# A change to a kernel

A Trainium2 kernel in Tile for eight cores. Each change is traced through the code before it is run; then its result is given, and at the end why.

## The reference

~~~python
import numpy as np
import jax
import jax.numpy as jnp
def _softmax(x, axis=-1):
    return jax.nn.softmax(x, axis=axis)
def _gelu(x):
    return jax.nn.gelu(x, approximate=True)
def _silu(x):
    return jax.nn.silu(x)
def _sigmoid(x):
    return jax.nn.sigmoid(x)
def _layernorm(x, axis=-1, eps=1e-5):
    m = jnp.mean(x, axis=axis, keepdims=True)
    v = jnp.var(x, axis=axis, keepdims=True)
    return (x - m) / jnp.sqrt(v + eps)
def _scatter_add(tgt, idx, src, axis=0):
    return tgt.at[idx].add(src)
def _segment_sum(src, seg, n):
    return jax.ops.segment_sum(src, seg, n)
kernel_name = 'mk_conv_seq_d1_conv_nchw256_4bc06a'
def setup_float32(seed: int = 0):
    np.random.seed(seed)
    _w = jnp.asarray
    def _rec_inputs():
        import jax
        import jax.numpy as jnp
        _gk = jax.random.key(0)
        x = 7.22e-05 + 1 * jax.random.normal(jax.random.fold_in(_gk, 1), (32, 256, 32, 32), jnp.float32)
        return x
    x = _rec_inputs()
    def _L0_conv_setup():
        import jax, jax.numpy as jnp
        import numpy as np
        T_FRAME = 8
        BN_EPS = 1e-05
        def _conv1x1(x_flat, w, b):
            return jnp.einsum('oc,ncp->nop', w, x_flat) + b[None, :, None]
        key = jax.random.key(0)
        ks = jax.random.split(key, 9)
        N, C, H, W = (32, 256, 32, 32)
        scale = 1.0 / np.sqrt(C)
        return {'x': jax.random.normal(ks[0], (N, C, H, W), dtype=jnp.float32), 'w1': jax.random.normal(ks[1], (C, C), dtype=jnp.float32) * scale, 'b1': jax.random.normal(ks[2], (C,), dtype=jnp.float32) * 0.01, 'w2': jax.random.normal(ks[3], (C, C), dtype=jnp.float32) * scale, 'b2': jax.random.normal(ks[4], (C,), dtype=jnp.float32) * 0.01, 'w0': jax.random.normal(ks[5], (C, C), dtype=jnp.float32) * scale, 'b0': jax.random.normal(ks[6], (C,), dtype=jnp.float32) * 0.01, 'gamma': jax.random.normal(ks[7], (C,), dtype=jnp.float32) * 0.1 + 1.0, 'beta': jax.random.normal(ks[8], (C,), dtype=jnp.float32) * 0.01}
    _L0_conv_all = _L0_conv_setup()
    _L0_conv_in = {k: v for k, v in _L0_conv_all.items() if k in ('w1', 'b1', 'w2', 'b2', 'w0', 'b0', 'gamma', 'beta', )}
    del _L0_conv_all
    return {
        "x": x,
        "L0_conv_w1": _L0_conv_in["w1"],
        "L0_conv_b1": _L0_conv_in["b1"],
        "L0_conv_w2": _L0_conv_in["w2"],
        "L0_conv_b2": _L0_conv_in["b2"],
        "L0_conv_w0": _L0_conv_in["w0"],
        "L0_conv_b0": _L0_conv_in["b0"],
        "L0_conv_gamma": _L0_conv_in["gamma"],
        "L0_conv_beta": _L0_conv_in["beta"],
    }
def reference_float32(x, L0_conv_w1, L0_conv_b1, L0_conv_w2, L0_conv_b2, L0_conv_w0, L0_conv_b0, L0_conv_gamma, L0_conv_beta):
    import jax
    import jax.numpy as jnp
    def _L0_conv_ref(x, w1, b1, w2, b2, w0, b0, gamma, beta):
        import jax, jax.numpy as jnp
        import numpy as np
        T_FRAME = 8
        BN_EPS = 1e-05
        def _conv1x1(x_flat, w, b):
            return jnp.einsum('oc,ncp->nop', w, x_flat) + b[None, :, None]
        N, C, H, W = x.shape
        T = T_FRAME
        V = N // T
        xv = x.reshape(V, T, C, H, W)
        x1 = jnp.concatenate([xv[:, :1], xv[:, :-1]], axis=1)
        x2 = jnp.concatenate([x1[:, :1], x1[:, :-1]], axis=1)
        HW = H * W
        xf = x.reshape(N, C, HW)
        x1f = x1.reshape(N, C, HW)
        x2f = x2.reshape(N, C, HW)
        phi1 = _conv1x1(x1f, w1, b1)
        phi2 = _conv1x1(x2f, w2, b2)
        phi0 = _conv1x1(xf, w0, b0)
        scores = jnp.einsum('nca,ncb->nab', phi1, phi2) * C ** (-0.5)
        attn = jax.nn.softmax(scores, axis=2)
        out = jnp.einsum('ntg,ncg->nct', attn, phi0)
        out = out.reshape(N, C, H, W)
        mean = jnp.mean(out, axis=(0, 2, 3), keepdims=True)
        var = jnp.var(out, axis=(0, 2, 3), keepdims=True)
        out = (out - mean) * jax.lax.rsqrt(var + BN_EPS)
        out = out * gamma[None, :, None, None] + beta[None, :, None, None]
        return x + out
    def _gn(v, G=32, eps=1e-5):
        B_, C_, H_, W_ = v.shape
        g = v.reshape(B_, G, C_ // G, H_, W_)
        m = jnp.mean(g, axis=(2, 3, 4), keepdims=True)
        s = jnp.var(g, axis=(2, 3, 4), keepdims=True)
        return ((g - m) / jnp.sqrt(s + eps)).reshape(v.shape)
    def _ln_c(v, eps=1e-6):
        m = jnp.mean(v, axis=1, keepdims=True)
        s = jnp.var(v, axis=1, keepdims=True)
        return (v - m) / jnp.sqrt(s + eps)
    def _ln_t(v, eps=1e-5):
        m = jnp.mean(v, axis=-1, keepdims=True)
        s = jnp.var(v, axis=-1, keepdims=True)
        return (v - m) / jnp.sqrt(s + eps)
    def _to_tokens(v):
        B_, C_, H_, W_ = v.shape
        return v.reshape(B_, C_, H_ * W_).transpose(0, 2, 1)
    def _from_tokens(t, like):
        B_, C_, H_, W_ = like.shape
        return t.transpose(0, 2, 1).reshape(B_, C_, H_, W_)
    x = _L0_conv_ref(x, L0_conv_w1, L0_conv_b1, L0_conv_w2, L0_conv_b2, L0_conv_w0, L0_conv_b0, L0_conv_gamma, L0_conv_beta)
    return x
_drawn_inputs = setup_float32
def setup_float32(seed=0):
    import zlib
    import numpy as np
    out = dict(_drawn_inputs(seed))
    spreads = {}
    factors = {'L0_conv_b1': 8.0, 'L0_conv_b2': 8.0, 'L0_conv_b0': 8.0, 'L0_conv_beta': 8.0}
    for name, (base, spread) in spreads.items():
        noise = np.random.default_rng([zlib.crc32(name.encode()), seed]).standard_normal(out[name].shape)
        drawn = base * np.exp(spread * noise) if base else spread * noise
        out[name] = jnp.asarray(drawn.astype(out[name].dtype))
    for name, factor in factors.items():
        out[name] = (out[name] * factor).astype(out[name].dtype)
    return out
def setup_inputs():
    return {k: jnp.asarray(v).astype(jnp.bfloat16) for k, v in setup_float32(0).items()}
def reference(**inputs):
    out = reference_float32(**{k: v.astype(jnp.float32) for k, v in inputs.items()})
    return jax.tree.map(lambda v: v.astype(jnp.bfloat16), out)
~~~

## The kernel

This version passes the check below.

~~~python
import contextlib
from concourse import bass, mybir
from concourse.libnrt import PhysicalAddress, logical_to_physical_core_id
from concourse.kernels.custom_comms.operand import get_peer_info
from concourse.masks import make_identity
BF = mybir.dt.bfloat16
F32 = mybir.dt.float32
F32R = mybir.dt.float32r
ET = mybir.EngineType
ACT = mybir.ActivationFunctionType
ALU = mybir.AluOpType
AX = mybir.AxisListType
P = 128
T = 8
NTOT = 32 * 1024
EPS = 1e-5
GROUP = [list(range(8))]
def input_shard_spec():
    return {"x": (("core_a", "core_b"), None, None, None)}
def route_to_rank0(arm):
    lg0 = arm.logical - arm.logical % 8
    p0 = PhysicalAddress.from_phys(
        logical_to_physical_core_id(lg0, arm.node_id_4, trn_type="TRN2"), node_id=arm.node_id_4)
    return get_peer_info(arm.pa, p0)
def kernel(tc, ins, outs):
    nc = tc.nc
    with contextlib.ExitStack() as es:
        es.enter_context(tc.manual_schedule(engines={ET.PE, ET.Activation, ET.DVE, ET.SP}))
        body(tc, nc, ins, outs, es)
def body(tc, nc, ins, outs, es):
    out = outs[0]
    x = ins["x"]
    pid = nc.sync.partition_id()
    h = pid % 2
    xv = x.rearrange("f (c p) y z -> f p c (y z)", p=P)
    keep = es.enter_context(tc.sbuf_pool(name="keep", bufs=1))
    ps = es.enter_context(tc.psum_pool(name="ps", bufs=1))
    psx = [tc.psum_pool(name="ps0", bufs=1)]
    psx.append(psx[0].__enter__())
    def S_tile(name):
        return ps.tile([P, 2, 512], F32, name=name, tag="S", bufs=2)
    def S3_tile(name):
        return psx[1].tile([P, 2, 512], F32, name=name, tag="S3", bufs=1)
    def u_tile(name, dt=F32, n=512):
        return ps.tile([P, n], dt, name=name, tag="u", bufs=2)
    def x_tile(name, n=512):
        return psx[1].tile([P, n], F32, name=name, tag="x", bufs=2)
    w1 = keep.tile([P, 2, 256], BF, name="w1")
    w2 = keep.tile([P, 2, 256], BF, name="w2")
    w0 = keep.tile([P, 2, 256], BF, name="w0")
    xin = keep.tile([P, 2, T, 1024], BF, name="xin")
    vb = keep.tile([2, P], BF, name="vb")
    vecs = keep.tile([4, P], BF, name="vecs")
    def load_x(f):
        nc.sync.dma_start(out=xin[:, :, f, 0:512], in_=xv[f][:, :, bass.ds(h * 512, 512)])
        nc.sync.dma_start(out=xin[:, :, f, 512:1024], in_=xv[f][:, :, bass.ds(512 - h * 512, 512)])
    def row(nm):
        return ins[nm].rearrange("(o p) -> o p", p=P)
    nc.scalar.dma_start(out=w1[:], in_=ins["L0_conv_w1"].rearrange("(o p) c -> p o c", p=P))
    nc.gpsimd.dma_start(out=w2[:], in_=ins["L0_conv_w2"].rearrange("(o p) c -> p o c", p=P))
    load_x(0)
    nc.sync.dma_start(out=w0[:], in_=ins["L0_conv_w0"].rearrange("(o p) c -> p o c", p=P))
    nc.scalar.dma_start(out=vb[:], in_=row("L0_conv_b1"))
    nc.gpsimd.dma_start(out=vecs[0:2, :], in_=row("L0_conv_gamma"))
    nc.gpsimd.dma_start(out=vecs[2:4, :], in_=row("L0_conv_beta"))
    ident = keep.tile([P, P], BF, name="ident")
    make_identity(nc, ident[:])
    junk = keep.tile([P, 512], BF, name="junk")
    nc.vector.memset(junk[:], 0.0)
    warm = S3_tile("warm")
    def warm_pe(n):
        for _ in range(n):
            nc.tensor.matmul(warm[:, 0, :], lhsT=junk[:, 0:P], rhs=junk[:], start=True, stop=True)
    warm_pe(6)
    z = keep.tile([P, T, 2, 512], BF, name="z")
    stat = keep.tile([P, 4, T], F32, name="stat")
    pkt = keep.tile([P, 2, 4], F32, name="pkt")
    nmax = keep.tile([P, 28], F32, name="nmax")
    Lsum = keep.tile([P, 28], F32, name="Lsum")
    Rall = keep.tile([P, 28], F32, name="Rall")
    p1 = tc.sbuf_pool(name="p1", bufs=1)
    p1e = p1.__enter__()
    pe = tc.sbuf_pool(name="pE", bufs=4)
    pE = pe.__enter__()
    xT = p1e.tile([P, T, 8, 256], BF, name="xT")
    nhalf = keep.tile([P, 2], F32, name="nhalf")
    nc.gpsimd.memset(nhalf[:], -0.5)
    def tr_x(f):
        for c in range(2):
            nc.sync.dma_start_transpose(out=xT[:, f, :, c * P:(c + 1) * P], in_=xin[:, c, f, :])
    load_x(1)
    tr_x(0)
    load_x(2)
    tr_x(1)
    m_sb = keep.tile([P, 2, 256], BF, name="m_sb")
    r_sb = keep.tile([P, 2], F32, name="r_sb")
    w0T = keep.tile([P, 2, 256], BF, name="w0T")
    vcol = keep.tile([P, 4], F32, name="vcol")
    b1c = keep.tile([P, 2], BF, name="b1c")
    attn = [(0, 0)] + [(t - 1, t - 2) for t in range(2, T)]
    a_of = [0, 0] + list(range(1, 7))
    qs, ETs, Us = {}, {}, {}
    late = []
    def do_q(i, banks=None, on_act=False):
        f1 = attn[i][0]
        qs[i] = pE.tile([P, 2, 512], BF, name=f"q{i}", tag="q", bufs=3)
        ETs[i] = pE.tile([P, 8, 512], BF, name=f"ET{i}", tag="ET")
        if banks is None:
            banks = [x_tile(f"qp{i}_{half}")[:] for half in range(2)]
        for half in range(2):
            for kh in range(2):
                nc.tensor.matmul(banks[half], lhsT=m_sb[:, kh, half * P:(half + 1) * P], rhs=xin[:, kh, f1, 0:512],
                                 start=kh == 0, stop=kh == 1)
        if on_act:
            nc.scalar.activation(qs[i][:, 0, :], banks[0], ACT.Identity, bias=r_sb[:, 0:1])
        else:
            nc.vector.tensor_scalar(qs[i][:, 0, :], banks[0], r_sb[:, 0:1], None, ALU.add)
        nc.scalar.activation(qs[i][:, 1, :], banks[1], ACT.Identity, bias=r_sb[:, 1:2])
    def flush():
        while late:
            late.pop(0)()
    def do_S(i, tb, tile=S_tile, on_pool=False):
        f2 = attn[i][1]
        sp = tile(f"sp{i}_{tb}")
        k = i * 4 + tb
        for kh in range(2):
            for n in range(2):
                nc.tensor.matmul(sp[:, n, :], lhsT=qs[i][:, kh, tb * P:(tb + 1) * P],
                                 rhs=xin[:, kh, f2, n * 512:(n + 1) * 512], start=kh == 0, stop=kh == 1)
        nc.vector.tensor_reduce(nmax[:, k:k + 1], sp[:], AX.XY, ALU.max, negate=True)
        flush()
        E = pE.tile([P, 1024], BF, name=f"E{i}_{tb}", tag="E", bufs=8)
        nc.scalar.activation(E[:], sp[:].rearrange("p n t -> p (n t)"), ACT.Exp, bias=nmax[:, k:k + 1],
                             accum_out=Lsum[:, k:k + 1])
        def norm():
            nc.vector.reciprocal(Rall[:, k:k + 1], Lsum[:, k:k + 1])
            if on_pool:
                nc.gpsimd.tensor_scalar(E[:], E[:], Rall[:, k:k + 1], 1.0, ALU.mult, ALU.mult)
            else:
                nc.vector.tensor_scalar(E[:], E[:], Rall[:, k:k + 1], None, ALU.mult)
            nc.sync.dma_start_transpose(out=ETs[i][:, :, tb * P:(tb + 1) * P], in_=E[:])
        late.append(norm)
    ups = {}
    def do_U(f, c, part):
        if part == 0:
            ups[f, c] = u_tile(f"up{f}_{c}")
        if f not in Us:
            Us[f] = keep.tile([P, 2, 512], BF, name=f"U{f}", tag="U", bufs=2)
        up = ups[f, c]
        for j in range(4 * part, 4 * part + 4):
            nc.tensor.matmul(up[:], lhsT=xT[:, f, j, c * P:(c + 1) * P], rhs=ETs[a_of[f]][:, j, :],
                             start=j == 0, stop=j == 7)
        if part == 1:
            nc.vector.tensor_copy(Us[f][:, c, :], up[:])
    squares = []
    def do_Z(f):
        zp = [x_tile(f"zp{f}_{o}") for o in range(2)]
        for o in range(2):
            for c in range(2):
                nc.tensor.matmul(zp[o][:], lhsT=w0T[:, c, o * P:(o + 1) * P], rhs=Us[f][:, c, :],
                                 start=c == 0, stop=c == 1)
        for o in range(2):
            nc.scalar.activation(z[:, f, o, :], zp[o][:], ACT.Identity, accum_out=stat[:, o, f:f + 1])
            squares.append((f, o))
    def square():
        f, o = squares.pop(0)
        sq = keep.tile([P, 512], BF, name=f"sq{f}_{o}", tag="sq", bufs=1)
        nc.scalar.activation(sq[:], z[:, f, o, :], ACT.Square, accum_out=stat[:, 2 + o, f:f + 1])
    vp = u_tile("vp", BF, 1024)
    nc.tensor.transpose(vp[:, 0:2], vb[:], ident[0:2, 0:2])
    nc.vector.tensor_copy(b1c[:], vp[:, 0:2])
    mp = [S_tile(f"mp{mh}") for mh in range(2)]
    for mh in range(2):
        for oh in range(2):
            nc.tensor.matmul(mp[mh][:, 0, 0:256], lhsT=w1[:, oh, mh * P:(mh + 1) * P], rhs=w2[:, oh, :],
                             start=oh == 0, stop=oh == 1)
    nc.vector.tensor_scalar(m_sb[:, 0, :], mp[0][:, 0, 0:256], 1.0 / 16, None, ALU.mult)
    nc.scalar.activation(m_sb[:, 1, :], mp[1][:, 0, 0:256], ACT.Identity, scale=1.0 / 16)
    rp = u_tile("rp")
    for mh in range(2):
        for oh in range(2):
            nc.tensor.matmul(rp[:, mh:mh + 1], lhsT=w2[:, oh, mh * P:(mh + 1) * P], rhs=b1c[:, oh:oh + 1],
                             start=oh == 0, stop=oh == 1)
    nc.vector.tensor_scalar(r_sb[:], rp[:, 0:2], 1.0 / 16, None, ALU.mult)
    do_q(0, [u_tile("q0a")[:], u_tile("q0b")[:]])
    wp = S3_tile("wp")[:, 0, :].bitcast(BF)
    for c in range(2):
        for o in range(2):
            nc.tensor.transpose(wp[:, c * 256 + o * P:c * 256 + (o + 1) * P], w0[:, o, c * P:(c + 1) * P], ident[:])
    nc.tensor.transpose(wp[:, 512:516], vecs[:], ident[0:4, 0:4])
    nc.vector.tensor_copy(w0T[:], wp[:, 0:512].rearrange("p (c o) -> p c o", c=2))
    nc.vector.tensor_copy(vcol[:], wp[:, 512:516])
    do_S(0, 0, S_tile, True)
    do_S(0, 1, S_tile, True)
    do_q(1, [u_tile("q1a")[:], u_tile("q1b")[:]], on_act=True)
    do_S(0, 2, S3_tile, True)
    do_S(0, 3, S_tile)
    do_q(2, [u_tile("q2a")[:], u_tile("q2b")[:]], on_act=True)
    do_S(1, 0, S_tile, True)
    do_S(1, 1, S3_tile, True)
    load_x(3)
    do_S(1, 2, S_tile, True)
    do_S(1, 3, S_tile, True)
    tr_x(2)
    psx[0].__exit__(None, None, None)
    psx[:] = [tc.psum_pool(name="ps1", bufs=1)]
    psx.append(psx[0].__enter__())
    n = 0
    for unit in range(4 * T - 4):
        f, c, part = unit // 4, unit // 2 % 2, unit % 2
        do_U(f, c, part)
        if f > 0 and unit % 4 == 0:
            do_Z(f - 1)
        if unit % 4 == 2 and f < 4:
            do_q(f + 3)
        if n < 20 and unit >= 1.05 * n:
            do_S(2 + n // 4, n % 4)
            n += 1
        else:
            flush()
        if unit % 4 == 0 and f + 3 < T:
            tr_x(f + 3)
        if unit % 4 == 2 and f + 4 < T:
            load_x(f + 4)
        if f > 0 and unit % 4 in (1, 2):
            square()
    fl = T - 1
    Us[fl] = keep.tile([P, 2, 512], BF, name=f"U{fl}", tag="U", bufs=2)
    ul = {}
    rows = [slice(0, 384), slice(384, 512)]
    def U_part(th, c):
        t = rows[th]
        up = ul[th, c] = u_tile(f"upl{th}_{c}", n=t.stop - t.start)
        for j in range(8):
            nc.tensor.matmul(up[:], lhsT=xT[:, fl, j, c * P:(c + 1) * P], rhs=ETs[a_of[fl]][:, j, t],
                             start=j == 0, stop=j == 7)
        nc.vector.tensor_copy(Us[fl][:, c, t], up[:])
    def Z_part(th):
        t = rows[th]
        n = t.stop - t.start
        zp = [x_tile(f"zpl{th}_{o}", n=n) for o in range(2)]
        for c in range(2):
            for o in range(2):
                nc.tensor.matmul(zp[o][:], lhsT=w0T[:, c, o * P:(o + 1) * P], rhs=Us[fl][:, c, t],
                                 start=c == 0, stop=c == 1)
        acc = [stat[:, i, fl:fl + 1] if th == 0 else pkt[:, 1, i:i + 1] for i in range(4)]
        zs = [z[:, fl, o, t] for o in range(2)]
        sq = [keep.tile([P, n], BF, name=f"sql{th}_{o}", tag=f"sql{th}{o}") for o in range(2)]
        nc.scalar.activation(zs[0], zp[0][:], ACT.Identity, accum_out=acc[0])
        nc.vector.tensor_scalar(zs[1], zp[1][:], 1.0, None, ALU.mult, ALU.add, accum_out=acc[1])
        nc.scalar.activation(sq[0][:], zs[0], ACT.Square, accum_out=acc[2])
        nc.vector.scalar_tensor_tensor(sq[1][:], zs[1], 1.0, zs[1], ALU.mult, ALU.mult, accum_out=acc[3])
    U_part(0, 0)
    do_Z(fl - 1)
    U_part(0, 1)
    square()
    square()
    U_part(1, 0)
    Z_part(0)
    U_part(1, 1)
    nc.vector.tensor_reduce(pkt[:, 0, :], stat[:], AX.X, ALU.add)
    pe.__exit__(None, None, None)
    p1.__exit__(None, None, None)
    tail = es.enter_context(tc.sbuf_pool(name="tail", bufs=1))
    recv = [tail.tile([P, T, 2, 512], BF, name=f"recv{r}") for r in range(1, 8)]
    Z_part(1)
    psx[0].__exit__(None, None, None)
    gath = keep.tile([P, 16, 4], F32, name="gath")
    zpool = keep
    zout = z
    ov = out.rearrange("(v t) (h p) y x -> v t p h (y x)", v=4, h=2)
    with tc.collective(replica_groups=GROUP, shared_outs=[gath[:]] + [r[:] for r in recv], sems=T + 2) as cc:
        inc = cc.remote_dma_broadcast_einops(gath[:].rearrange("p (r a) k -> p r (a k)", a=2), pkt[:].rearrange("p a k -> p (a k)"), remote_sem=cc.sems[T + 1], repeat="R p f -> S p R f")
        cc.wait_inc(cc.sems[T + 1], inc, acquire=[gath[:]])
        sm = keep.tile([P, 16], F32, name="sm")
        st, m2, var, rstd, a, b, mg = sm[:, 0:4], *(sm[:, 4 + 2 * i:6 + 2 * i] for i in range(6))
        nc.vector.tensor_reduce(st, gath[:].rearrange("p r k -> p k r"), AX.X, ALU.add)
        nc.vector.scalar_tensor_tensor(m2, st[:, 0:2], 1.0 / (NTOT * NTOT), st[:, 0:2], ALU.mult, ALU.mult)
        nc.vector.scalar_tensor_tensor(var, st[:, 2:4], 1.0 / NTOT, m2, ALU.mult, ALU.subtract)
        nc.vector.tensor_scalar(var, var, 0.0, EPS, ALU.max, ALU.add)
        nc.gpsimd.tensor_tensor(rstd, var, nhalf[:], ALU.pow)
        nc.vector.scalar_tensor_tensor(mg, st[:, 0:2], 1.0 / NTOT, vcol[:, 0:2], ALU.mult, ALU.mult)
        nc.vector.tensor_tensor(mg, mg, rstd, ALU.mult)
        nc.vector.tensor_tensor(b, vcol[:, 2:4], mg, ALU.subtract)
        nc.vector.tensor_tensor(a, rstd, vcol[:, 0:2], ALU.mult)
        def on_dve(zt, f, o):
            nc.vector.tensor_scalar(zt[:, o, :], z[:, f, o, :], a[:, o:o + 1], b[:, o:o + 1], ALU.mult, ALU.add)
        def on_act(zt, f, o):
            nc.scalar.activation(zt[:, o, :], z[:, f, o, :], ACT.Identity, bias=b[:, o:o + 1], scale=a[:, o:o + 1])
        zts = {}
        def scale(f):
            zt = zts[f] = keep.tile([P, 2, 512], BF, name=f"zt{f}", tag="zt", bufs=4)
            on_act(zt, f, 1 if f == 0 else 0)
            if f in (1, 2, 3):
                nc.gpsimd.tensor_scalar(zt[:, 1, :], z[:, f, 1, :], a[:, 1:2], b[:, 1:2], ALU.mult, ALU.add)
            else:
                on_dve(zt, f, 0 if f == 0 else 1)
        def add(f, o=slice(0, 2)):
            nc.vector.tensor_tensor(zout[:, f, o], zts[f][:, o], xin[:, o, f, 0:512], ALU.add)
        scale(0)
        add(0, slice(0, 1))
        scale(1)
        add(0, slice(1, 2))
        for f in range(1, T):
            if f + 1 < T:
                scale(f + 1)
            add(f)
        def sem_of(r, k):
            return cc.sems[0 if r < 4 else T] if k == 0 else cc.sems[k]
        for arm in tc.SwitchCoreId([ET.Pool, ET.SP], n=256):
            r = arm.logical % 8
            if r == 0:
                cc.wait_entry_barrier(synchronizes=[])
                def store(s, k, o=slice(0, 2)):
                    src = zout if s == 0 else recv[s - 1]
                    nc.sync.dma_start(out=ov[s // 2, k][:, o, (s % 2) * 512:(s % 2) * 512 + 512], in_=src[:, k, o])
                store(0, 0, slice(0, 1))
                store(0, 0, slice(1, 2))
                for k in range(1, 5):
                    store(0, k)
                cc.wait_inc(sem_of(1, 0), 16 * 3, acquire=[y[:, 0] for y in recv[0:3]])
                for s in range(1, 4):
                    store(s, 0)
                cc.wait_inc(sem_of(4, 0), 8 * 4, acquire=[y[:, 0] for y in recv[3:]])
                for s in range(4, 8):
                    store(s, 0)
                for k in range(1, T):
                    if k == 1:
                        for own in range(5, T):
                            store(0, own)
                    cc.wait_inc(cc.sems[k], 16 * 3 + 8 * 4, acquire=[y[:, k] for y in recv])
                    for s in range(1, 8):
                        store(s, k)
            else:
                i = route_to_rank0(arm)
                for k in range(T):
                    cc.remote_dma(recv[r - 1][:, k], zout[:, k], remote_sem=sem_of(r, k), pid=i.peer_pid,
                                  routing_id=i.peer_routing_id, dma_engine_mask=i.peer_dma_mask)
~~~

## The check

Each version is built for the chip and then run in the instruction-level simulator with its race detector on. The run must end, and the outputs must be finite and agree with the reference within bounds. A version can fail by a data race, a semaphore race, a deadlock, NaN or inf, wrong values, a read of memory that it has not written, or a refusal by the build. The simulator fills memory that was never written with NaN and refuses most reads of bytes that still belong to an earlier tile. Tile gives a tile its slot at its first write; tiles of one tag take their slots in the order in which the code first writes them, while other ready work may be reordered; a deadlock over slots is found when the kernel is built.

## Change 1, to the kernel above

~~~diff
--- before.py
+++ after.py
@@ -73,8 +73,8 @@
             nc.tensor.matmul(warm[:, 0, :], lhsT=junk[:, 0:P], rhs=junk[:], start=True, stop=True)
     warm_pe(6)
     z = keep.tile([P, T, 2, 512], BF, name="z")
-    stat = keep.tile([P, 4, T], F32, name="stat")
-    pkt = keep.tile([P, 2, 4], F32, name="pkt")
+    stat = keep.tile([P, 4, T - 1], F32, name="stat")
+    pkt = keep.tile([P, 3, 4], F32, name="pkt")
     nmax = keep.tile([P, 28], F32, name="nmax")
     Lsum = keep.tile([P, 28], F32, name="Lsum")
     Rall = keep.tile([P, 28], F32, name="Rall")
@@ -83,8 +83,8 @@
     pe = tc.sbuf_pool(name="pE", bufs=4)
     pE = pe.__enter__()
     xT = p1e.tile([P, T, 8, 256], BF, name="xT")
-    nhalf = keep.tile([P, 2], F32, name="nhalf")
-    nc.gpsimd.memset(nhalf[:], -0.5)
+    ones = keep.tile([P, 1], F32, name="ones")
+    nc.gpsimd.memset(ones[:], 1.0)
     def tr_x(f):
         for c in range(2):
             nc.sync.dma_start_transpose(out=xT[:, f, :, c * P:(c + 1) * P], in_=xin[:, c, f, :])
@@ -224,6 +224,8 @@
             load_x(f + 4)
         if f > 0 and unit % 4 in (1, 2):
             square()
+    scr = keep.tile([P, 2], F32, name="scr")
+    nc.scalar.activation(scr[:, 0:1], ones[:], ACT.Sqrt)
     fl = T - 1
     Us[fl] = keep.tile([P, 2, 512], BF, name=f"U{fl}", tag="U", bufs=2)
     ul = {}
@@ -243,43 +245,49 @@
             for o in range(2):
                 nc.tensor.matmul(zp[o][:], lhsT=w0T[:, c, o * P:(o + 1) * P], rhs=Us[fl][:, c, t],
                                  start=c == 0, stop=c == 1)
-        acc = [stat[:, i, fl:fl + 1] if th == 0 else pkt[:, 1, i:i + 1] for i in range(4)]
+        acc = [pkt[:, 1 + th, i:i + 1] for i in range(4)]
         zs = [z[:, fl, o, t] for o in range(2)]
         sq = [keep.tile([P, n], BF, name=f"sql{th}_{o}", tag=f"sql{th}{o}") for o in range(2)]
         nc.scalar.activation(zs[0], zp[0][:], ACT.Identity, accum_out=acc[0])
         nc.vector.tensor_scalar(zs[1], zp[1][:], 1.0, None, ALU.mult, ALU.add, accum_out=acc[1])
         nc.scalar.activation(sq[0][:], zs[0], ACT.Square, accum_out=acc[2])
-        nc.vector.scalar_tensor_tensor(sq[1][:], zs[1], 1.0, zs[1], ALU.mult, ALU.mult, accum_out=acc[3])
+        def rest():
+            nc.vector.scalar_tensor_tensor(sq[1][:], zs[1], 1.0, zs[1], ALU.mult, ALU.mult, accum_out=acc[3])
+        return rest
+    do_Z(fl - 1)
     U_part(0, 0)
-    do_Z(fl - 1)
+    for f, o in squares:
+        sq = keep.tile([P, 512], BF, name=f"sqd{f}_{o}", tag="sqd", bufs=1)
+        nc.vector.scalar_tensor_tensor(sq[:], z[:, f, o, :], 1.0, z[:, f, o, :], ALU.mult, ALU.mult,
+                                       accum_out=stat[:, 2 + o, f:f + 1])
     U_part(0, 1)
-    square()
-    square()
+    nc.vector.tensor_reduce(pkt[:, 0, :], stat[:], AX.X, ALU.add)
     U_part(1, 0)
-    Z_part(0)
+    rest = Z_part(0)
     U_part(1, 1)
-    nc.vector.tensor_reduce(pkt[:, 0, :], stat[:], AX.X, ALU.add)
+    rest()
     pe.__exit__(None, None, None)
     p1.__exit__(None, None, None)
     tail = es.enter_context(tc.sbuf_pool(name="tail", bufs=1))
     recv = [tail.tile([P, T, 2, 512], BF, name=f"recv{r}") for r in range(1, 8)]
-    Z_part(1)
+    Z_part(1)()
     psx[0].__exit__(None, None, None)
-    gath = keep.tile([P, 16, 4], F32, name="gath")
+    gath = keep.tile([P, 24, 4], F32, name="gath")
     zpool = keep
     zout = z
     ov = out.rearrange("(v t) (h p) y x -> v t p h (y x)", v=4, h=2)
-    with tc.collective(replica_groups=GROUP, shared_outs=[gath[:]] + [r[:] for r in recv], sems=T + 2) as cc:
-        inc = cc.remote_dma_broadcast_einops(gath[:].rearrange("p (r a) k -> p r (a k)", a=2), pkt[:].rearrange("p a k -> p (a k)"), remote_sem=cc.sems[T + 1], repeat="R p f -> S p R f")
-        cc.wait_inc(cc.sems[T + 1], inc, acquire=[gath[:]])
+    with tc.collective(replica_groups=GROUP, shared_outs=[gath[:]] + [r[:] for r in recv], sems=2 * T + 1) as cc:
+        inc = cc.remote_dma_broadcast_einops(gath[:].rearrange("p (r a) k -> p r (a k)", a=3), pkt[:].rearrange("p a k -> p (a k)"), remote_sem=cc.sems[2 * T], repeat="R p f -> S p R f")
+        cc.wait_inc(cc.sems[2 * T], inc, acquire=[gath[:]])
         sm = keep.tile([P, 16], F32, name="sm")
         st, m2, var, rstd, a, b, mg = sm[:, 0:4], *(sm[:, 4 + 2 * i:6 + 2 * i] for i in range(6))
         nc.vector.tensor_reduce(st, gath[:].rearrange("p r k -> p k r"), AX.X, ALU.add)
         nc.vector.scalar_tensor_tensor(m2, st[:, 0:2], 1.0 / (NTOT * NTOT), st[:, 0:2], ALU.mult, ALU.mult)
         nc.vector.scalar_tensor_tensor(var, st[:, 2:4], 1.0 / NTOT, m2, ALU.mult, ALU.subtract)
         nc.vector.tensor_scalar(var, var, 0.0, EPS, ALU.max, ALU.add)
-        nc.gpsimd.tensor_tensor(rstd, var, nhalf[:], ALU.pow)
+        nc.scalar.activation(rstd, var, ACT.Sqrt)
         nc.vector.scalar_tensor_tensor(mg, st[:, 0:2], 1.0 / NTOT, vcol[:, 0:2], ALU.mult, ALU.mult)
+        nc.vector.reciprocal(rstd, rstd)
         nc.vector.tensor_tensor(mg, mg, rstd, ALU.mult)
         nc.vector.tensor_tensor(b, vcol[:, 2:4], mg, ALU.subtract)
         nc.vector.tensor_tensor(a, rstd, vcol[:, 0:2], ALU.mult)
@@ -291,10 +299,7 @@
         def scale(f):
             zt = zts[f] = keep.tile([P, 2, 512], BF, name=f"zt{f}", tag="zt", bufs=4)
             on_act(zt, f, 1 if f == 0 else 0)
-            if f in (1, 2, 3):
-                nc.gpsimd.tensor_scalar(zt[:, 1, :], z[:, f, 1, :], a[:, 1:2], b[:, 1:2], ALU.mult, ALU.add)
-            else:
-                on_dve(zt, f, 0 if f == 0 else 1)
+            on_dve(zt, f, 0 if f == 0 else 1)
         def add(f, o=slice(0, 2)):
             nc.vector.tensor_tensor(zout[:, f, o], zts[f][:, o], xin[:, o, f, 0:512], ALU.add)
         scale(0)
@@ -306,30 +311,32 @@
                 scale(f + 1)
             add(f)
         def sem_of(r, k):
-            return cc.sems[0 if r < 4 else T] if k == 0 else cc.sems[k]
+            return cc.sems[2 * k + (r >= 4)]
+        extra = {f: keep.tile([P, 2, 512], BF, name=f"extra{f}") for f in (6, 7)}
         for arm in tc.SwitchCoreId([ET.Pool, ET.SP], n=256):
             r = arm.logical % 8
             if r == 0:
                 cc.wait_entry_barrier(synchronizes=[])
                 def store(s, k, o=slice(0, 2)):
-                    src = zout if s == 0 else recv[s - 1]
-                    nc.sync.dma_start(out=ov[s // 2, k][:, o, (s % 2) * 512:(s % 2) * 512 + 512], in_=src[:, k, o])
+                    src = recv[s - 1][:, k] if s else extra[k] if k in extra else zout[:, k]
+                    nc.sync.dma_start(out=ov[s // 2, k][:, o, (s % 2) * 512:(s % 2) * 512 + 512], in_=src[:, o])
+                for f in (7, 6):
+                    for o in range(2):
+                        nc.gpsimd.tensor_scalar(extra[f][:, o, :], z[:, f, o, :], a[:, o:o + 1], b[:, o:o + 1],
+                                                ALU.mult, ALU.add)
+                    nc.gpsimd.tensor_tensor(extra[f][:], extra[f][:], xin[:, :, f, 0:512], ALU.add)
                 store(0, 0, slice(0, 1))
                 store(0, 0, slice(1, 2))
-                for k in range(1, 5):
-                    store(0, k)
-                cc.wait_inc(sem_of(1, 0), 16 * 3, acquire=[y[:, 0] for y in recv[0:3]])
-                for s in range(1, 4):
-                    store(s, 0)
-                cc.wait_inc(sem_of(4, 0), 8 * 4, acquire=[y[:, 0] for y in recv[3:]])
-                for s in range(4, 8):
-                    store(s, 0)
-                for k in range(1, T):
+                for f in (1, 7, 2, 3, 6, 4):
+                    store(0, f)
+                for k in range(T):
                     if k == 1:
-                        for own in range(5, T):
-                            store(0, own)
-                    cc.wait_inc(cc.sems[k], 16 * 3 + 8 * 4, acquire=[y[:, k] for y in recv])
-                    for s in range(1, 8):
+                        store(0, 5)
+                    cc.wait_inc(sem_of(1, k), 16 * 3, acquire=[y[:, k] for y in recv[0:3]])
+                    for s in range(1, 4):
+                        store(s, k)
+                    cc.wait_inc(sem_of(4, k), 8 * 4, acquire=[y[:, k] for y in recv[3:]])
+                    for s in range(4, 8):
                         store(s, k)
             else:
                 i = route_to_rank0(arm)
~~~

### Trace

**Step 1. The hunks in order.**
- `stat` shrinks to `[P, 4, 7]` and `pkt` grows to `[P, 3, 4]`.
- `nhalf` goes. `ones` `[P, 1]` arrives, with a Pool memset.
- After the unit loop, `scr` `[P, 2]` arrives with an ACT `Sqrt` of `ones`.
- `Z_part` writes its sums to `pkt[:, 1 + th]` and returns `rest`. `do_Z(fl - 1)` goes ahead of `U_part(0, 0)`. The last squares run on DVE through tag `sqd`, and the `stat` reduction moves earlier.
- `gath` becomes `[P, 24, 4]`. The collective takes 17 semaphores, with the broadcast on index 16.
- `rstd` comes from ACT `Sqrt` plus a DVE reciprocal instead of a Pool power.
- `scale` no longer uses Pool.
- `sem_of` becomes `2 * k + (r >= 4)`.
- `extra[6]` and `extra[7]` (`[P, 2, 512]` BF each) are filled by Pool in rank 0's arm, and `store` reads them in place of `zout`.
- The store order and the waits in that arm change.

**Step 2. Are all columns of `stat` and `pkt` written before they are read?**
The loop has 28 units, so f runs 0 to 6. `do_Z(f - 1)` runs at units 4, 8, ..., 24 and covers frames 0 to 5, appending two squares each time. The two `square()` calls at units 4f+1 and 4f+2 pop both, so the list is empty at unit 27.
The moved `do_Z(6)` appends (6,0) and (6,1), and `for f, o in squares` writes `stat[:, 2, 6]` and `stat[:, 3, 6]`. `stat[:, 0:2, 6]` comes from `do_Z(6)`. All 28 values precede the reduction into `pkt[:, 0, :]`.
`pkt[:, 1]` gets i = 0, 1, 2 in `Z_part(0)` and i = 3 in `rest()`. `pkt[:, 2]` is filled by `Z_part(1)()`. The twelve floats per core are complete.

**Step 3. Can the new order in the tail block itself?**
PE issues Z6, U00, U01, U10, Z-part 0, U11, then Z-part 1. U10 needs a `u` slot freed by the DVE copy of U00, which comes first on DVE. The DVE squares after that copy need only ACT's output of Z6, whose matmuls now precede U00.
Z-part 0 needs the copies of U00 and U01, both earlier on DVE, and its two `x` slots come from Z6 once ACT has drained them. U11 needs the copy of U01. The two `sqd` tiles share one slot, and both are used by DVE alone, the second after the first. No cycle appears.
`rest` keeps its own call's `sq`, `zs` and `acc`, since those are locals of `Z_part`.

**Step 4. Space.**
`keep` gains 4096 bytes for `extra` and 1024 for `sqd`. Its larger tiles are `xin` 32768, `z` 16384, five weight tiles 5120, `zt` 8192, `U` 4096, and the `sq` and `sql` tags 3072. With `extra`, `sqd` and the small tiles it reaches about 78 KB. `recv` takes 7 × 16384 = 114688. The sum is near 193,000 bytes against the roughly 208 KiB (212,992) that the Trainium skill's SBUF page calls usable, so it fits.

**Step 5. Gather and statistics.**
Eight cores × a = 3 give 24 rows, matching `gath`. The reduction over `"p r k -> p k r"` adds all 24, covering frames 0 to 6 and both row pieces of frame 7.
`var` is clamped to at least 0 and `EPS` is added before `Sqrt`, and `reciprocal(rstd, rstd)` precedes the first use of `rstd` in `mg`. This gives the same 1/sqrt(var + eps). The ScalarE page recommends a VectorE reciprocal with a `Sqrt` ACTIVATE. The early `Sqrt` on `ones` reads a memset tile, and `scr` has no reader.

**Step 6. Semaphores.**
For k = 0 the indices are 0 and 1; for k = 4 they are 8 and 9; for k = 7 they are 14 and 15. The broadcast has 16, so 17 suffice without sharing.
Ranks 1 to 3 increment index 2k, awaited at 48; ranks 4 to 7 increment 2k + 1, awaited at 32. The old combined count, 16*3 + 8*4 = 80, equals the two new counts together. The acquires `recv[0:3]` and `recv[3:]` match stores s = 1..3 and s = 4..7.

**Step 7. Stores of rank 0's own frames.**
Frame 0 goes in halves, then 1, 7, 2, 3, 6, 4, and frame 5 at k = 1. All eight appear once. `src` is now sliced by frame first and `src[:, o]` is `[P, 2, 512]` or its half, so the shapes match.

**Step 8. What does `extra` read?**
Pool computes `z[:, f, o, :] * a + b` for f = 7 and 6, then adds `xin[:, :, f, 0:512]`. The operands are all in SBUF and the shapes agree, so Pool may run it. But is `z` still the attention output there?
The code keeps `zout = z`, and `add` writes `zout[:, f, o]` from `zts[f][:, o]` plus `xin`. The unchanged loop `for f in range(1, T)` runs `add(1)` to `add(7)` on every core, before `tc.SwitchCoreId`. With f = 6 it issues `scale(7)` then `add(6)`; with f = 7 it issues `add(7)`.
So `z[:, 6]` and `z[:, 7]` already hold a·z + b + x when the arm's Pool instructions are reached in program order.

**Step 9. Could Pool read the older bytes or race?**
Tile tracks read-after-write on the tile's accesses, and `add` on DVE is an earlier write to the same bytes of `z`. The Pool read therefore waits for it. That rules out a race and makes the stale-input reading impossible; the read sees the final output of the frame.
`extra` becomes a·(a·z + b + x) + b + x.

**Step 10. Size of the error.**
The correct value is y = a·z + b + x; the stored one is a·y + b + x. With x of unit spread, y has spread above 1. `a` is gamma divided by the spread of the attention output. That output is a softmax average over 1024 positions, so its spread is well below 1 and `a` is well above 1. The error exceeds the correct values themselves.
It covers `store(0, 7)` and `store(0, 6)`: all 256 channels of 512 positions in two frames. Everything stays finite.

**Step 11. Weighing.**
The order in the tail, the space, the gather and the semaphores close. The double application of scale, shift and residual in frames 6 and 7 of rank 0's half is certain on every schedule, because `zout = z` and the `add` loop still covers those frames. The forecast is a run that ends with finite but wrong output.

Verdict before the run: it gives wrong values (chance of passing: 4 in 100).

### Result

The version gave wrong values.

~~~text
AssertionError: relative error 2.967672e+00 > 2e-2
assert 2.9676723377643106 < 0.02
~~~

## Trying a fix

Steps 8 and 9 found it: relative error 2.967672 against 2e-2 is `extra[6]` and `extra[7]` built from `z` after `add`. The repair keeps those two frames of `z` unscaled while ranks 1 to 7 still send finished ones; their `zt` slots have no later claimant and can hold the sums.

~~~diff
--- before.py
+++ after.py
@@ -302,5 +302,6 @@
             on_dve(zt, f, 0 if f == 0 else 1)
         def add(f, o=slice(0, 2)):
-            nc.vector.tensor_tensor(zout[:, f, o], zts[f][:, o], xin[:, o, f, 0:512], ALU.add)
+            y = zts[f][:, o] if f >= 6 else zout[:, f, o]
+            nc.vector.tensor_tensor(y, zts[f][:, o], xin[:, o, f, 0:512], ALU.add)
         scale(0)
         add(0, slice(0, 1))
@@ -342,4 +343,5 @@
                 i = route_to_rank0(arm)
                 for k in range(T):
-                    cc.remote_dma(recv[r - 1][:, k], zout[:, k], remote_sem=sem_of(r, k), pid=i.peer_pid,
+                    y = zts[k][:] if k >= 6 else zout[:, k]
+                    cc.remote_dma(recv[r - 1][:, k], y, remote_sem=sem_of(r, k), pid=i.peer_pid,
                                   routing_id=i.peer_routing_id, dma_engine_mask=i.peer_dma_mask)
~~~

With frames 6 and 7 summed in place in `zts`, Pool reads the attention output and applies scale, shift and residual once. The sends keep their shape, `[P, 2, 512]`, and the semaphore counts stay. No tile is added, and tag `zt` with four slots hands out none after frame 7, so both sources live through the sends. The remaining risk is a second fault behind the wrong values, such as in the new statistics path; it looks small. Chance of passing: 88 in 100.

The patched version passed the check.

The run confirms in the simulator, not on a chip, that the in-place sums in `zts[6]` and `zts[7]` and the sends from them give right outputs. The patch cures the fault: `z[:, 6]` and `z[:, 7]` stay unscaled, and `extra` with its Pool instructions remains. It adds no wait or tile. It gives up nothing of the change; on rank 0 the `zts` sums of these frames have no reader, whereas in change 1 Pool read the `zout` sums through `z`.

## Why change 1 failed

Ordered accesses give a reader whatever the last write left. The code makes `z` and `zout` one tile, so a reader of the attention output has to come before `add` on that frame. Before the change every reader did: the squares, `on_act`, `on_dve` and the Pool instruction in `scale` ran ahead of it, and rank 0 stored the finished `zout`. A chip would compute the same double application, since the arithmetic is in the program.

The trace in hindsight. Step 8 decided it, and step 9 ruled out the older bytes. Recounted: 17 semaphores, 24 gather rows and 114688 bytes of `recv` hold; `keep` comes to about 77,500 bytes. The first result already agrees with steps 3 and 4, since the run reached the comparison. The patched version keeps the moved DVE squares of step 3, the `Sqrt` form of step 5, the indices of step 6 and the store order of step 7, and its pass bears them out in the simulator, together though not one by one.

To carry over. When a change recomputes a result from an input tile, check whether an alias such as `zout = z` has let an earlier loop overwrite that input in place; ordering between the two accesses then guarantees the wrong value rather than preventing it.
